# A change to a kernel

A Trainium2 kernel in Tile for eight cores. Each change is traced through the code before it is run; then its result is given, and at the end why.

## The inputs

From the reference program:

~~~python
kernel_name = 'mk_sandwich_d1_jaxref_r4_922294'
~~~

The reference program's inputs, by name, type and shape, before any split over the cores:

~~~text
L0_attn_x: bfloat16 [4, 2048, 256]
L0_attn_w_q: bfloat16 [256, 256]
L0_attn_w_k: bfloat16 [256, 256]
L0_attn_w_v: bfloat16 [256, 256]
L0_attn_w_o: bfloat16 [256, 256]
L0_attn_b_o: bfloat16 [256]
L0_ffn_gate_w: bfloat16 [8, 256]
L0_ffn_gate_b: bfloat16 [8]
L0_ffn_w1: bfloat16 [8, 512, 256]
L0_ffn_b1: bfloat16 [8, 512]
L0_ffn_w3: bfloat16 [8, 512, 256]
L0_ffn_b3: bfloat16 [8, 512]
L0_ffn_w2: bfloat16 [8, 256, 256]
L0_ffn_b2: bfloat16 [8, 256]
L0_ffn_sw1: bfloat16 [512, 256]
L0_ffn_sb1: bfloat16 [512]
L0_ffn_sw3: bfloat16 [512, 256]
L0_ffn_sb3: bfloat16 [512]
L0_ffn_sw2: bfloat16 [256, 256]
L0_ffn_sb2: bfloat16 [256]
~~~

## The kernel

This version passes the check below. Lines that stand in the diff are not repeated here, as marked.

~~~python
# ... lines 1 to 3 stand in the diff
from concourse import mybir
from concourse.kernels.custom_comms.mesh import tile_mesh_allgather_device
F32 = mybir.dt.float32
BF = mybir.dt.bfloat16
I32 = mybir.dt.int32
AF = mybir.ActivationFunctionType
OP = mybir.AluOpType
AX = mybir.AxisListType
D = 256
S = 2048
NQ = 1024
NE = 8
BIG = 3.0e38
ALL = [list(range(8))]
def input_shard_spec():
    e = ("core_a", "core_b", "hbm")
    return {
        "L0_attn_x": (("core_a", "core_b"), None, None),
        "L0_ffn_w1": (e, None, None),
        "L0_ffn_w3": (e, None, None),
        "L0_ffn_w2": (e, None, None),
# ... lines 25 to 30 stand in the diff
    i = 64 * kt + (p % 64)
    return 2 * i + np.where(p < 64, c, 1 - c)
def _masks():
    m = np.zeros((2, 128, 192), np.float32)
    for c in range(2):
        k = _key_tok(2, c)[:, None]
        t = 2 * (128 + np.arange(64))[None, :] + c
        m[c, :, 0:64] = np.where(k <= t, BIG, 0.0)
        k = _key_tok(1, c)[:, None]
        t = 2 * np.arange(128)[None, :] + c
        m[c, :, 64:192] = np.where((k <= t) | ((k < 196) & (t < 196)), BIG, 0.0)
    return m
def _consts():
    c = np.zeros((128, 257), np.float32)
    c[:, 0:128] = np.eye(128)
    for j in range(4):
        c[32 * j + 16, 128 + 32 * j:128 + 32 * j + 32] = 1.0
        c[32 * j + 16, 256] = 1.0
    return c
def kernel(tc, ins, outs):
    nc = tc.nc
    nc_v, nc_s, nc_t, nc_g = nc.vector, nc.scalar, nc.tensor, nc.gpsimd
    x_in = ins["L0_attn_x"]
    out = outs[0]
    pid = nc.partition_id()
    par = pid % 2
    opar = 1 - par
# ... lines 58 to 137 stand in the diff
            t = mp.tile([128, n], F32, name=tagp + "t")
            nc_v.tensor_scalar(ve[:], v, 1e-5, None, OP.add)
            nc_v.tensor_scalar(y[:].bitcast(I32), ve[:].bitcast(I32), 1, None, OP.logical_shift_right)
            nc_v.tensor_scalar(y[:].bitcast(I32), y[:].bitcast(I32), -1.0, 1597463007.0, OP.mult, OP.add)
            for _ in range(3):
                nc_v.scalar_tensor_tensor(t[:], y[:], -0.5, y[:], OP.mult, OP.mult)
                nc_v.tensor_tensor(t[:], t[:], ve[:], OP.mult)
                nc_v.scalar_tensor_tensor(y[:], t[:], 1.5, y[:], OP.add, OP.mult)
            return y
        def stats(srcs, tagp):
            n = len(srcs)
            bs = mp.tile([128, n, 6], F32, name=tagp + "bs")
            mv = mp.tile([128, n, 2], F32, name=tagp + "mv")
            for i, s_ in enumerate(srcs):
# ... lines 152 to 234 stand in the diff
                return wall[:, e, o_:o_ + 128]
            return wsh[:, n, dk, par_, 128 * half:128 * half + 128]
        def w2(e, fk):
# ... lines 238 to 414 stand in the diff
        tile_mesh_allgather_device(tc, ga[:, :, :], od[:, :], replica_groups=ALL)
        with tc.If(pid == 0):
# ... lines 417 to 420 stand in the diff
~~~

## The check

Each version is built for the chip and then run in the instruction-level simulator with its race detector on. The run must end, and the outputs must be finite and agree with the reference within bounds. A version can fail by a data race, a semaphore race, a deadlock, NaN or inf, wrong values, a read of memory that it has not written, or a refusal by the build. The simulator fills memory that was never written with NaN and refuses most reads of bytes that still belong to an earlier tile. Tile gives a tile its slot at its first write; tiles of one tag take their slots in the order in which the code first writes them, while other ready work may be reordered; a deadlock over slots is found when the kernel is built. The race detector takes semaphore waits and drains, with what follows from them, as order. Queue order serves between TensorE's matmuls and transposes, except in the row-tile case below; on another engine it does not order a compute instruction's write after an earlier compute instruction's read, whatever the distance. It also counts as data races, when nothing orders them, two engines on one PSUM bank and 32-partition quadrant, reads included; two matmuls from different row tiles of one tiling mode into one bank and quadrant; and two Pool instructions in which different Q7 cores both read or both write the same 16 partitions, the cores being counted from each operand's start partition. A wait on an engine's compute instruction covers its earlier compute instructions. Most reads of SBUF or PSUM bytes last written under another tensor's name are refused, padding included.

## Change 1, to the kernel above

~~~diff
--- before.py
+++ after.py
@@ -1,3 +1,4 @@
+from collections import deque
 import numpy as np
 import concourse.bass as bass
 import concourse.tile as tile
@@ -25,6 +26,10 @@
         "L0_ffn_sw1": (e, None),
         "L0_ffn_sw3": (e, None),
         "L0_ffn_sw2": (e, None),
+        "L0_ffn_b1": (e, None),
+        "L0_ffn_b3": (e, None),
+        "L0_ffn_sb1": (e,),
+        "L0_ffn_sb3": (e,),
     }
 def _key_tok(kt, c):
     p = np.arange(128)
@@ -58,80 +63,76 @@
     mask_d = nc.inline_tensor(_masks(), name="mask_c")
     const_d = nc.inline_tensor(_consts(), name="const_c")
     with tc.sbuf_pool(name="w", bufs=1) as wp, tc.sbuf_pool(name="mo", bufs=2) as mp, \
-            tc.psum_pool(name="sc", bufs=2) as scp, tc.psum_pool(name="wk", bufs=2) as wkp:
+            tc.psum_pool(name="sc", bufs=2) as scp, tc.psum_pool(name="hp", bufs=2) as hp, \
+            tc.psum_pool(name="yp", bufs=1) as yp, tc.psum_pool(name="vp", bufs=1) as vp, \
+            tc.sbuf_pool(name="pp", bufs=10) as ppool:
         tmpc = tc.sbuf_pool(name="tmp", bufs=1)
         tp = tmpc.__enter__()
-        xk = tp.tile([128, 16, D], BF, name="xk")
+        xk = wp.tile([128, 16, D], BF, name="xk")
         xv = x_in[0].rearrange("(k i two) d -> two i k d", i=64, two=2)
-        for a in range(0, 16, 4):
+        def load_x(a):
             nc.sync.dma_start(xk[0:64, a:a + 4, :], xv[bass.ds(par, 1), :, a:a + 4, :].rearrange("o i k d -> (o i) k d"))
-            nc.scalar.dma_start(xk[64:128, a:a + 4, :], xv[bass.ds(opar, 1), :, a:a + 4, :].rearrange("o i k d -> (o i) k d"))
+            nc.sync.dma_start(xk[64:128, a:a + 4, :], xv[bass.ds(opar, 1), :, a:a + 4, :].rearrange("o i k d -> (o i) k d"))
+        cst = wp.tile([128, 257], BF, name="cst")
+        nc_g.dma_start(cst[:], const_d[:, :])
+        load_x(0)
+        wn = tp.tile([128, 4, 2, D], BF, name="wn")
+        for n, k in enumerate(("w_q", "w_k", "w_v", "w_o")):
+            nc.scalar.dma_start(wn[:, n], ins["L0_attn_" + k].rearrange("(a p) d -> p a d", p=128))
+        en = tp.tile([128, 2, 4, D], BF, name="en")
+        bcol = tp.tile([128, 2, 4, 1], BF, name="bcol")
+        e2 = tp.tile([128, 2, D], BF, name="e2")
+        sn = tp.tile([64, 2, D], BF, name="sn")
+        scol = tp.tile([64, 2, 1], BF, name="scol")
+        s2 = tp.tile([32, D], BF, name="s2")
+        for n in range(2):
+            k = ("1", "3")[n]
+            ev_ = ins["L0_ffn_w" + k][0].rearrange("(a p two) d -> two p a d", p=128, two=2)
+            bv_ = ins["L0_ffn_b" + k][0].rearrange("(a p two) -> two p a", p=128, two=2)
+            sv = ins["L0_ffn_sw" + k].rearrange("(p two) d -> two p d", two=2)
+            sb_ = ins["L0_ffn_sb" + k].rearrange("(p two) -> two p", two=2)
+            for q in range(2):
+                nc.scalar.dma_start(en[:, n, 2 * q:2 * q + 2], ev_[q])
+                nc.sync.dma_start(bcol[:, n, 2 * q:2 * q + 2], bv_[q][:, :, None])
+                nc.scalar.dma_start(sn[32 * q:32 * q + 32, n], sv[q])
+                nc.sync.dma_start(scol[32 * q:32 * q + 32, n], sb_[q][:, None])
+        nc.scalar.dma_start(e2[:], ins["L0_ffn_w2"][0].rearrange("(a p) f -> p a f", p=128))
+        nc.scalar.dma_start(s2[:], ins["L0_ffn_sw2"][:, :])
+        for a in range(4, 16, 4):
+            load_x(a)
         xo = wp.tile([128, 8, D], BF, name="xo")
         xq = x_in[0].rearrange("(k i two) d -> two i k d", i=128, two=2)
-        cst = wp.tile([128, 257], BF, name="cst")
-        nc_g.dma_start(cst[:], const_d[:, :])
+        nc.sync.dma_start(xo[:], xq[bass.ds(par, 1)].rearrange("o i k d -> (o i) k d"))
         kone = wp.tile([128, 1], F32, name="kone")
         nc_v.tensor_copy(kone[:], cst[:, 256:257])
         msk = wp.tile([128, 192], BF, name="msk")
         nc_g.dma_start(msk[:], mask_d[bass.ds(par, 1), :, :].rearrange("o p f -> (o p) f"))
         ident = cst[:, 0:128]
         sel = cst[:, 128:256]
-        wn = tp.tile([128, 4, 2, D], BF, name="wn")
-        for n, k in enumerate(("w_q", "w_k", "w_v", "w_o")):
-            nc.sync.dma_start(wn[:, n], ins["L0_attn_" + k].rearrange("(a p) d -> p a d", p=128))
-        nc.sync.dma_start(xo[:], xq[bass.ds(par, 1)].rearrange("o i k d -> (o i) k d"))
-        en = tp.tile([128, 2, 4, D], BF, name="en")
-        for n, k in enumerate(("w1", "w3")):
-            ev_ = ins["L0_ffn_" + k][0].rearrange("(a p two) d -> two p a d", p=128, two=2)
-            for q in range(2):
-                nc.scalar.dma_start(en[:, n, 2 * q:2 * q + 2], ev_[q])
-        e2 = tp.tile([128, 2, D], BF, name="e2")
-        nc.scalar.dma_start(e2[:], ins["L0_ffn_w2"][0].rearrange("(a p) f -> p a f", p=128))
-        sn = tp.tile([64, 2, D], BF, name="sn")
-        for n, k in enumerate(("sw1", "sw3")):
-            sv = ins["L0_ffn_" + k].rearrange("(p two) d -> two p d", two=2)
-            nc.scalar.dma_start(sn[0:32, n], sv[0])
-            nc.scalar.dma_start(sn[32:64, n], sv[1])
-        s2 = tp.tile([32, D], BF, name="s2")
-        nc.scalar.dma_start(s2[:], ins["L0_ffn_sw2"][:, :])
         gn = tp.tile([8, D], BF, name="gn")
         nc_g.dma_start(gn[:], ins["L0_ffn_gate_w"][:, :])
         gb = wp.tile([128, 8], F32, name="gb")
         nc_g.dma_start(gb[:], ins["L0_ffn_gate_b"][None, :].to_broadcast([128, 8]))
-        bn = tp.tile([9, 2, 512], BF, name="bn")
         b2n = wp.tile([9, D], BF, name="b2n")
-        for n, k in enumerate(("b1", "b3")):
-            nc_g.dma_start(bn[0:8, n], ins["L0_ffn_" + k][:, :])
-            nc_g.dma_start(bn[8:9, n], ins["L0_ffn_s" + k][None, :])
         nc_g.dma_start(b2n[0:8], ins["L0_ffn_b2"][:, :])
         nc_g.dma_start(b2n[8:9], ins["L0_ffn_sb2"][None, :])
-        def wk(shape, dt, name):
-            return wkp.tile(shape, dt, name=name, tag="wk")
-        wqk = wp.tile([128, 2, 2, 512], BF, name="wqk")
-        nc_g.memset(wqk[:], 0.0)
-        wv = wp.tile([128, 2, D], BF, name="wv")
-        wo = wp.tile([128, 4, D], BF, name="wo")
-        won = tp.tile([128, 2, 16, 32], BF, name="won")
-        nc_g.memset(won[:], 0.0)
-        nc_v.tensor_copy(won[:, :, :, 0:16], wn[:, 3].rearrange("p a (h m) -> p a h m", m=16))
-        for n in range(3):
-            ps = wk([128, 2, 2, 128], BF, "wtp")
-            for dk in range(2):
-                for a in range(2):
-                    nc_t.transpose(ps[:, dk, a, :], wn[:, n, a, 128 * dk:128 * dk + 128], ident)
-            if n < 2:
-                for dk in range(2):
-                    nc_v.tensor_copy(wqk[:, n, dk].rearrange("p (h m) -> p h m", m=32)[:, :, 0:16],
-                                     ps[:, dk].rearrange("p a (h m) -> p (a h) m", m=16))
+        def hb(shape, dt, name):
+            return hp.tile(shape, dt, name=name, tag="h")
+        def big(shape, dt, name):
+            return scp.tile(shape, dt, name=name, tag="sc")
+        ev = [0]
+        def evac(o, i, bias=None):
+            ev[0] += 1
+            if ev[0] % 2 == 0:
+                if bias is None:
+                    nc_s.copy(o, i)
+                else:
+                    nc_s.activation(o, i, AF.Identity, bias=bias)
             else:
-                nc_v.tensor_copy(wv[:].rearrange("p a f -> p (a f)"), ps[:].rearrange("p k a f -> p (k a f)"))
-        for b in range(2):
-            ps = wk([128, 2, 2, 128], BF, "wtp2")
-            for g in range(2):
-                for a in range(2):
-                    nc_t.transpose(ps[:, g, a, :], won[:, a].rearrange("p h m -> p (h m)")[:, 128 * (2 * b + g):128 * (2 * b + g) + 128], ident)
-            nc_v.tensor_copy(wo[:, 2 * b:2 * b + 2].rearrange("p g o -> p (g o)"), ps[:].rearrange("p g a o -> p (g a o)"))
-        nc.sync.dma_start(wo[16:17, 0, :], ins["L0_attn_b_o"][None, :])
+                if bias is None:
+                    nc_v.tensor_copy(o, i)
+                else:
+                    nc_v.tensor_scalar(o, i, bias, None, OP.add)
         def rstd(v, n, tagp):
             ve = mp.tile([128, n], F32, name=tagp + "ve")
             y = mp.tile([128, n], F32, name=tagp + "y")
@@ -152,83 +153,125 @@
                 nc_v.bn_stats(bs[:, i, :], s_)
                 nc_v.bn_aggr(mv[:, i, :], bs[:, i, :])
             return mv, rstd(mv[:, :, 1], n, tagp)
-        xT = tp.tile([128, 2, S], BF, name="xT")
+        wqk = wp.tile([128, 2, 2, 512], BF, name="wqk")
+        nc_g.memset(wqk[:], 0.0)
+        wv = wp.tile([128, 2, D], BF, name="wv")
+        wo = wp.tile([128, 4, D], BF, name="wo")
+        won = tp.tile([128, 2, 16, 32], BF, name="won")
+        nc_g.memset(won[:], 0.0)
         KT = wp.tile([128, 4, S], BF, name="KT")
         QT = wp.tile([128, 4, NQ], BF, name="QT")
         V = wp.tile([128, 16, 16, 32], BF, name="V")
         nc_g.memset(V[:, :, :, 16:32], 0.0)
         nc_g.memset(V[:, :, :, 16:17], 1.0)
-        ev = [0]
-        def evac(o, i, bias=None):
-            ev[0] += 1
-            if ev[0] % 2 == 0:
-                if bias is None:
-                    nc_s.copy(o, i)
+        def prep_attn():
+            for n in (1, 0, 2):
+                ps = big([128, 2, 2, 128], BF, "wtp")
+                for dk in range(2):
+                    for a in range(2):
+                        nc_t.transpose(ps[:, dk, a, :], wn[:, n, a, 128 * dk:128 * dk + 128], ident)
+                if n < 2:
+                    for dk in range(2):
+                        evac(wqk[:, n, dk].rearrange("p (h m) -> p h m", m=32)[:, :, 0:16],
+                             ps[:, dk].rearrange("p a (h m) -> p (a h) m", m=16))
                 else:
-                    nc_s.activation(o, i, AF.Identity, bias=bias)
-            else:
-                if bias is None:
-                    nc_v.tensor_copy(o, i)
-                else:
-                    nc_v.tensor_scalar(o, i, bias, None, OP.add)
-        for a in range(0, 16, 4):
-            mv, rs = stats([xk[:, a + i, :] for i in range(4)], "l1")
-            xl = tp.tile([128, 4, D], BF, name=f"xl{(a // 4) % 2}")
+                    evac(wv[:].rearrange("p a f -> p (a f)"), ps[:].rearrange("p k a f -> p (k a f)"))
+        def prep_wo():
+            nc_v.tensor_copy(won[:, :, :, 0:16], wn[:, 3].rearrange("p a (h m) -> p a h m", m=16))
+            for b in range(2):
+                ps = hb([128, 2, 2, 128], BF, "wtp2")
+                for g in range(2):
+                    for a in range(2):
+                        nc_t.transpose(ps[:, g, a, :], won[:, a].rearrange("p h m -> p (h m)")[:, 128 * (2 * b + g):128 * (2 * b + g) + 128], ident)
+                evac(wo[:, 2 * b:2 * b + 2].rearrange("p g o -> p (g o)"), ps[:].rearrange("p g a o -> p (g a o)"))
+            nc.sync.dma_start(wo[16:17, 0, :], ins["L0_attn_b_o"][None, :])
+        def stage(a):
+            ps_ = big if a == 0 else hb
+            mv, rs = stats([xk[:, 4 * a + i, :] for i in range(4)], "l1")
+            yield
+            xl = mp.tile([128, 4, D], BF, name="xl")
             for i in range(4):
-                nc_v.tensor_scalar(xl[:, i], xk[:, a + i], mv[:, i, 0:1], rs[:, i:i + 1], OP.subtract, OP.mult)
-            for i in range(0, 4, 2):
-                ps = wk([128, 2, 2, 128], BF, "xtp")
-                for u in range(2):
-                    for dk in range(2):
-                        nc_t.transpose(ps[:, dk, u, :], xl[:, i + u, 128 * dk:128 * dk + 128], ident)
-                evac(xT[:, :, 128 * (a + i):128 * (a + i) + 256], ps[:].rearrange("p k u f -> p k (u f)"))
-            c0 = 128 * a
+                eng = nc_v if a == 0 or i % 2 else nc_g
+                eng.tensor_scalar(xl[:, i], xk[:, 4 * a + i], mv[:, i, 0:1], rs[:, i:i + 1], OP.subtract, OP.mult)
+            yield
+            xT = mp.tile([128, 2, 512], BF, name="xT")
+            ps = ps_([128, 2, 4, 128], BF, "xtp")
+            for i in range(4):
+                for dk in range(2):
+                    nc_t.transpose(ps[:, dk, i, :], xl[:, i, 128 * dk:128 * dk + 128], ident)
+            for dk in range(2):
+                evac(xT[:, dk], ps[:, dk].rearrange("p u f -> p (u f)"))
+            yield
+            c0 = 512 * a
+            xq_ = [xT[:, dk].rearrange("p (k f) -> p k f", f=128)[:, :, 0:64] for dk in range(2)]
             for g in range(4):
-                ps = wk([128, 512], F32, "kps")
-                for dk in range(2):
-                    nc_t.matmul(ps[:], wqk[:, 1, dk, 128 * g:128 * g + 128], xT[:, dk, c0:c0 + 512], start=dk == 0, stop=dk == 1)
+                ps = ps_([128, 512], F32, "kps")
+                for dk in range(2):
+                    nc_t.matmul(ps[:], wqk[:, 1, dk, 128 * g:128 * g + 128], xT[:, dk], start=dk == 0, stop=dk == 1)
                 evac(KT[:, g, c0:c0 + 512], ps[:], kone[:, 0:1])
-            for g in range(4):
-                ps = wk([128, 256], F32, "qps")
-                for dk in range(2):
-                    nc_t.matmul(ps[:], wqk[:, 0, dk, 128 * g:128 * g + 128],
-                                xT[:, dk, c0:c0 + 512].rearrange("p (k f) -> p k f", f=128)[:, :, 0:64], start=dk == 0, stop=dk == 1)
-                evac(QT[:, g, 64 * a:64 * a + 256], ps[:])
-            for u in range(0, 4, 2):
-                ps = wk([128, 2, D], F32, "vps")
+                if g % 2:
+                    yield
+            for g in range(0, 4, 2):
+                ps = ps_([128, 2, 256], F32, "qps")
                 for w in range(2):
                     for dk in range(2):
-                        nc_t.matmul(ps[:, w], xT[:, dk, c0 + 128 * (u + w):c0 + 128 * (u + w) + 128], wv[:, dk], start=dk == 0, stop=dk == 1)
-                evac(V[:, a + u:a + u + 2, :, 0:16], ps[:].rearrange("p w (h m) -> p w h m", m=16))
+                        nc_t.matmul(ps[:, w], wqk[:, 0, dk, 128 * (g + w):128 * (g + w) + 128], xq_[dk], start=dk == 0, stop=dk == 1)
+                evac(QT[:, g:g + 2, 256 * a:256 * a + 256], ps[:])
+            yield
+            for u in range(0, 4, 2):
+                ps = ps_([128, 2, D], F32, "vps")
+                for w in range(2):
+                    for dk in range(2):
+                        nc_t.matmul(ps[:, w], xT[:, dk, 128 * (u + w):128 * (u + w) + 128], wv[:, dk], start=dk == 0, stop=dk == 1)
+                evac(V[:, 4 * a + u:4 * a + u + 2, :, 0:16], ps[:].rearrange("p w (h m) -> p w h m", m=16))
+            yield
         WC = 2880
         mine = tp.tile([128, WC], BF, name="mine")
         wall = wp.tile([128, 8, WC], BF, name="wall")
-        for n in range(2):
+        wsh = wp.tile([128, 2, 2, 2, 256], BF, name="wsh")
+        gT = wp.tile([128, 2, 8], BF, name="gT")
+        def prep_experts():
+            ec0 = tp.tile([128, 2, 4], F32, name="ec0")
+            nc_v.tensor_copy(ec0[:], en[:, :, :, 0])
+            for n in range(2):
+                for t in range(4):
+                    nc_v.tensor_scalar(en[:, n, t], en[:, n, t], ec0[:, n, t:t + 1], None, OP.subtract)
+            nc_v.tensor_copy(en[:, :, :, 0:1], bcol[:])
+            sc0 = tp.tile([64, 2], F32, name="sc0")
+            nc_v.tensor_copy(sc0[:], sn[:, :, 0])
+            for n in range(2):
+                nc_v.tensor_scalar(sn[:, n], sn[:, n], sc0[:, n:n + 1], None, OP.subtract)
+            nc_v.tensor_copy(sn[:, :, 0:1], scol[:])
+            for n in range(2):
+                for dk in range(2):
+                    ps = hb([128, 4, 128], BF, "etp")
+                    for t in range(4):
+                        nc_t.transpose(ps[:, t], en[:, n, t, 128 * dk:128 * dk + 128], ident)
+                    evac(mine[:, 1024 * n + 512 * dk:1024 * n + 512 * dk + 512], ps[:].rearrange("p t f -> p (t f)"))
+            ps = hb([128, 2, 2, 128], BF, "etp2")
+            for fk in range(2):
+                for a in range(2):
+                    nc_t.transpose(ps[:, fk, a], e2[:, a, 128 * fk:128 * fk + 128], ident)
+            evac(mine[:, 2048:2560], ps[:].rearrange("p k a f -> p (k a f)"))
+            ps = hb([128, 320], BF, "etp3")
+            for n in range(2):
+                for dk in range(2):
+                    o_ = 128 * n + 64 * dk
+                    nc_t.transpose(ps[:, o_:o_ + 64], sn[:, n, 128 * dk:128 * dk + 128], ident[0:64, 0:64])
+            for fk in range(2):
+                nc_t.transpose(ps[:, 256 + 32 * fk:256 + 32 * fk + 32], s2[:, 128 * fk:128 * fk + 128], ident[0:32, 0:32])
+            evac(mine[:, 2560:2880], ps[:])
+            tile_mesh_allgather_device(tc, wall[:], mine[:], "R p f -> S p R f", replica_groups=ALL)
+        def prep_rest():
+            ps = hb([128, 2, 8], BF, "gtp")
             for dk in range(2):
-                ps = wk([128, 4, 128], BF, "etp")
-                for t in range(4):
-                    nc_t.transpose(ps[:, t], en[:, n, t, 128 * dk:128 * dk + 128], ident)
-                evac(mine[:, 1024 * n + 512 * dk:1024 * n + 512 * dk + 512], ps[:].rearrange("p t f -> p (t f)"))
-        ps = wk([128, 2, 2, 128], BF, "etp2")
-        for fk in range(2):
-            for a in range(2):
-                nc_t.transpose(ps[:, fk, a], e2[:, a, 128 * fk:128 * fk + 128], ident)
-        evac(mine[:, 2048:2560], ps[:].rearrange("p k a f -> p (k a f)"))
-        ps = wk([128, 320], BF, "etp3")
-        for n in range(2):
-            for dk in range(2):
-                o_ = 128 * n + 64 * dk
-                nc_t.transpose(ps[:, o_:o_ + 64], sn[:, n, 128 * dk:128 * dk + 128], ident[0:64, 0:64])
-        for fk in range(2):
-            nc_t.transpose(ps[:, 256 + 32 * fk:256 + 32 * fk + 32], s2[:, 128 * fk:128 * fk + 128], ident[0:32, 0:32])
-        evac(mine[:, 2560:2880], ps[:])
-        tile_mesh_allgather_device(tc, wall[:], mine[:], "R p f -> S p R f", replica_groups=ALL)
-        wsh = wp.tile([128, 2, 2, 2, 256], BF, name="wsh")
-        for n in range(2):
-            for dk in range(2):
-                for q in range(2):
-                    o_ = 2560 + 128 * n + 64 * dk + 32 * q
-                    nc_g.tensor_copy(wsh[:, n, dk, q].rearrange("p (r f) -> p r f", f=32), wall[:, :, o_:o_ + 32])
+                nc_t.transpose(ps[:, dk], gn[:, 128 * dk:128 * dk + 128], ident[0:8, 0:8])
+            nc_v.tensor_copy(gT[:], ps[:])
+            for n in range(2):
+                for dk in range(2):
+                    for q in range(2):
+                        o_ = 2560 + 128 * n + 64 * dk + 32 * q
+                        nc_g.tensor_copy(wsh[:, n, dk, q].rearrange("p (r f) -> p r f", f=32), wall[:, :, o_:o_ + 32])
         def w13(e, n, dk, par_, half):
             if e < 8:
                 o_ = 1024 * n + 512 * dk + 256 * par_ + 128 * half
@@ -238,177 +281,219 @@
             if e < 8:
                 return wall[:, e, 2048 + 256 * fk:2048 + 256 * fk + 256]
             return wall[:, :, 2816 + 32 * fk:2816 + 32 * fk + 32]
-        gT = wp.tile([128, 2, 8], BF, name="gT")
-        ps = wk([128, 2, 8], BF, "gtp")
-        for dk in range(2):
-            nc_t.transpose(ps[:, dk], gn[:, 128 * dk:128 * dk + 128], ident[0:8, 0:8])
-        nc_v.tensor_copy(gT[:], ps[:])
-        bT = wp.tile([128, 2, 2, 2, 9], F32, name="bT")
-        ps = wk([128, 2, 2, 2, 10], BF, "btp")
-        for n in range(2):
-            bv = bn[:, n].rearrange("e (h p two) -> e two h p", two=2, h=2)
-            for q in range(2):
-                for h in range(2):
-                    nc_t.transpose(ps[:, n, q, h, 0:9], bv[:, q, h], ident[0:9, 0:9])
-        nc_v.tensor_copy(bT[:].rearrange("p a b c e -> p (a b c) e"), ps[:].rearrange("p a b c e -> p (a b c) e")[:, :, 0:9])
         outt = wp.tile([128, 8, D], BF, name="outt")
-        tmpc.__exit__(None, None, None)
-        ppc = tc.sbuf_pool(name="pp", bufs=16, reuse_waits="tile")
-        ppool = ppc.__enter__()
-        def attention(q0, nq):
-            res = []
-            nkt = (q0 + nq) // 64
-            for hg in range(4):
-                slots = []
-                cur, used = [], 0
-                for kt in range(nkt):
-                    lo = max(0, 64 * kt - q0)
-                    if kt == 1 and q0 == 0:
-                        lo = 0
-                    w_ = nq - lo
-                    if used + w_ > 512:
-                        slots.append((cur, used))
-                        cur, used = [], 0
-                    cur.append((kt, lo, w_, used))
-                    used += w_
-                slots.append((cur, used))
-                banks = [(s_, j) for s_ in slots for j in range(4)]
-                units = []
-                i = 0
-                while i < len(banks):
-                    u = [banks[i]]
-                    while len(u) < 3 and i + len(u) < len(banks) and banks[i + len(u)][0][1] == u[0][0][1]:
-                        u.append(banks[i + len(u)])
-                    units.append(u)
-                    i += len(u)
-                pvl = []
-                for u in units:
-                    nb, wid = len(u), u[0][0][1]
-                    sc = scp.tile([128, 3, 512], F32, name="sc")
-                    P = ppool.tile([128, 3, 512], BF, name="P")
-                    nk = max(len(b_[0][0]) for b_ in u)
-                    for z in range(nk):
-                        for b_, (s_, j) in enumerate(u):
-                            if z < len(s_[0]):
-                                kt, lo, w_, off = s_[0][z]
-                                nc_t.matmul(sc[:, b_, off:off + w_], KT[32 * j:32 * j + 32, hg, 128 * kt:128 * kt + 128],
-                                            QT[32 * j:32 * j + 32, hg, q0 + lo:q0 + nq], start=True, stop=True)
-                    nc_s.activation(P[:, 0:nb, 0:wid], sc[:, 0:nb, 0:wid], AF.Exp, scale=0.25)
-                    done = set()
-                    for b_, (s_, j) in enumerate(u):
-                        for kt, lo, w_, off in s_[0]:
-                            pvl.append((kt, j, P, b_, lo, w_, off))
-                            if kt == 1 and q0 == 0:
-                                mo, mw = 64, 128
-                            elif 64 * kt >= q0 and not kt == 0:
-                                mo, mw = 0, 64
-                            else:
-                                continue
-                            nc_v.tensor_tensor(P[:, b_, off:off + mw], P[:, b_, off:off + mw], msk[:, mo:mo + mw], OP.min)
-                pv = wk([128, nq], F32, "pv")
-                pvl.sort(key=lambda r: (r[0], r[1]))
-                for kt, j, P, b_, lo, w_, off in pvl:
-                    nc_t.matmul(pv[32 * j:32 * j + 32, lo:nq], V[:, kt, 4 * hg + j, :], P[:, b_, off:off + w_],
-                                start=kt == 0, stop=kt == nkt - 1)
-                cs = mp.tile([128, nq], BF, name="cs")
-                nc_v.tensor_copy(cs[:], pv[:])
-                sb = wk([128, nq], F32, "sb")
-                nc_t.matmul(sb[:], sel, cs[:], start=True, stop=True)
-                rc = mp.tile([128, nq], F32, name="rc")
-                nc_v.reciprocal(rc[:], sb[:])
-                cn = mp.tile([128, nq], BF, name=f"cn{hg}")
-                nc_v.tensor_tensor(cn[:], cs[:], rc[:], OP.mult)
-                res.append(cn)
-            return res
-        def post(ctx, q0, nq):
-            T = nq // 128
+        cw_d = nc.dram_tensor("cw_d", [4, 8, 256], BF)
+        def ffn(c, ctx):
+            q0, nq, T = 256 * c, 256, 2
+            tail = c == 3
+            at = hb([128, T, D], F32, "at")
+            for t in range(T):
+                for hg in range(4):
+                    nc_t.matmul(at[:, t], ctx[hg][:, 128 * t:128 * t + 128], wo[:, hg], start=hg == 0, stop=hg == 3)
+            mv, rs = stats([at[:, t] for t in range(T)], "l2")
             x1 = mp.tile([128, T, D], F32, name="x1")
-            at = []
-            for t in range(T):
-                ps = wk([128, D], F32, "at")
-                for hg in range(4):
-                    nc_t.matmul(ps[:], ctx[hg][:, 128 * t:128 * t + 128], wo[:, hg], start=hg == 0, stop=hg == 3)
-                asb = mp.tile([128, D], F32, name=f"asb{t}")
-                nc_v.tensor_copy(asb[:], ps[:])
-                at.append(asb)
-            mv, rs = stats([a_[:] for a_ in at], "l2")
-            for t in range(T):
-                nc_v.tensor_scalar(x1[:, t], at[t][:], mv[:, t, 0:1], rs[:, t:t + 1], OP.subtract, OP.mult)
-                nc_v.tensor_tensor(x1[:, t], x1[:, t], xo[:, q0 // 128 + t], OP.add)
+            for t in range(T):
+                nc_v.tensor_scalar(x1[:, t], at[:, t], mv[:, t, 0:1], rs[:, t:t + 1], OP.subtract, OP.mult)
+            yield
+            (nc_v if tail else nc_g).tensor_tensor(x1[:], x1[:], xo[:, q0 // 128:q0 // 128 + T], OP.add)
+            yield
             mv, rs = stats([x1[:, t] for t in range(T)], "l3")
             xt = mp.tile([128, T, D], BF, name="xt")
             for t in range(T):
-                nc_v.tensor_scalar(xt[:, t], x1[:, t], mv[:, t, 0:1], rs[:, t:t + 1], OP.subtract, OP.mult)
+                (nc_v if tail else nc_g).tensor_scalar(xt[:, t], x1[:, t], mv[:, t, 0:1], rs[:, t:t + 1], OP.subtract, OP.mult)
+            yield
             xtT = mp.tile([128, 2, nq], BF, name="xtT")
-            for t in range(T):
-                ps = wk([128, 2, 128], BF, "xtps")
-                for dk in range(2):
-                    nc_t.transpose(ps[:, dk], xt[:, t, 128 * dk:128 * dk + 128], ident)
-                nc_v.tensor_copy(xtT[:, :, 128 * t:128 * t + 128], ps[:])
-            cw = mp.tile([128, T, 9], F32, name="cw")
+            ps = hb([128, 2, T, 128], BF, "xtps")
+            for t in range(T):
+                for dk in range(2):
+                    nc_t.transpose(ps[:, dk, t], xt[:, t, 128 * dk:128 * dk + 128], ident)
+            nc_v.tensor_copy(xtT[:].rearrange("p k f -> p (k f)"), ps[:].rearrange("p k t f -> p (k t f)"))
+            yield
+            lg = hb([128, T, 8], F32, "lg")
+            for t in range(T):
+                for dk in range(2):
+                    nc_t.matmul(lg[:, t], xtT[:, dk, 128 * t:128 * t + 128], gT[:, dk], start=dk == 0, stop=dk == 1)
+            nc_v.memset(xtT[0:1, 0, :], 1.0)
+            mx = mp.tile([128, T, 1], F32, name="mx")
+            pr = mp.tile([128, T, 8], F32, name="pr")
+            bi = mp.tile([128, T, 8], F32, name="bi")
+            m8 = mp.tile([128, T, 8], F32, name="m8")
+            su = mp.tile([128, T, 1], F32, name="su")
             cwb = mp.tile([128, T, 9], BF, name="cwb")
+            nc_g.memset(cwb[:, :, 8:9], 1.0)
+            nc_v.tensor_reduce(out=mx[:, :, 0], in_=lg[:], axis=AX.X, op=OP.max)
+            nc_v.tensor_tensor(pr[:], lg[:], mx[:].to_broadcast([128, T, 8]), OP.subtract)
+            nc_s.activation(pr[:], pr[:], AF.Exp)
+            nc_v.tensor_reduce(out=su[:, :, 0], in_=pr[:], axis=AX.X, op=OP.add)
+            nc_v.reciprocal(su[:], su[:])
+            nc_v.tensor_tensor(pr[:], pr[:], su[:].to_broadcast([128, T, 8]), OP.mult)
+            nc_v.tensor_tensor(bi[:], pr[:], gb[:, None, :].to_broadcast([128, T, 8]), OP.add)
+            for t in range(T):
+                nc_v.max(m8[:, t], bi[:, t])
+            nc_v.tensor_tensor(bi[:], bi[:], m8[:, :, 1:2].to_broadcast([128, T, 8]), OP.is_ge)
+            nc_v.tensor_tensor(cwb[:, :, 0:8], bi[:], pr[:], OP.mult)
+            yield
             cwT = mp.tile([9, nq], BF, name="cwT")
-            for t in range(T):
-                ps = wk([128, 8], F32, "lg")
-                for dk in range(2):
-                    nc_t.matmul(ps[:], xtT[:, dk, 128 * t:128 * t + 128], gT[:, dk], start=dk == 0, stop=dk == 1)
-                sm = mp.tile([128, 40], F32, name="sm")
-                nc_v.tensor_reduce(out=sm[:, 0:1], in_=ps[:], axis=AX.X, op=OP.max, negate=True)
-                nc_s.activation(sm[:, 8:16], ps[:], AF.Exp, bias=sm[:, 0:1], accum_out=sm[:, 1:2])
-                nc_v.reciprocal(sm[:, 2:3], sm[:, 1:2])
-                nc_v.tensor_scalar(sm[:, 8:16], sm[:, 8:16], sm[:, 2:3], None, OP.mult)
-                nc_v.tensor_tensor(sm[:, 16:24], sm[:, 8:16], gb[:], OP.add)
-                nc_v.max(sm[:, 24:32], sm[:, 16:24])
-                nc_v.scalar_tensor_tensor(cw[:, t, 0:8], sm[:, 16:24], sm[:, 25:26], sm[:, 8:16], OP.is_ge, OP.mult)
-                nc_v.memset(cw[:, t, 8:9], 1.0)
-                nc_v.tensor_copy(cwb[:, t], cw[:, t])
-                nc_v.tensor_scalar(cw[:, t], cw[:, t], 0.5, None, OP.mult)
-                ps = wk([9, 128], BF, "cwt")
-                nc_t.transpose(ps[:], cwb[:, t], ident)
-                nc_v.tensor_copy(cwT[:, 128 * t:128 * t + 128], ps[:])
-            return x1, xtT, cw, cwT
-        def expert(e, xtT, nq, ncol=None):
-            pe = mp.tile([128, 2, nq], BF, name="pe")
-            po = mp.tile([128, 2, nq], BF, name="po")
-            for half in range(2):
-                for q, dst in ((0, pe), (1, po)):
-                    ps = wk([128, 2, nq], F32, "h")
-                    for n in range(2):
+            ps = hb([9, T, 128], BF, "cwt")
+            for t in range(T):
+                nc_t.transpose(ps[:, t], cwb[:, t], ident)
+            nc_v.tensor_copy(cwT[:], ps[:].rearrange("p t f -> p (t f)"))
+            cwB = mp.tile([128, 8, nq], BF, name="cwB")
+            nc.sync.dma_start(cw_d[c], cwT[0:8, :])
+            nc.sync.dma_start(cwB[:], cw_d[c:c + 1].to_broadcast([128, 8, nq]))
+            yield
+            y = yp.tile([128, T, D], F32, name="y", tag="y")
+            for t in range(T):
+                nc_t.matmul(y[:, t], cwT[:, 128 * t:128 * t + 128], b2n[:], start=True, stop=False)
+            def down(e, a_, last):
+                for t in range(T):
+                    for fk in range(2):
+                        nc_t.matmul(y[:, t], a_[:, fk, 128 * t:128 * t + 128], w2(e, fk), start=False, stop=last and fk == 1)
+            prev = None
+            for e in (8, 0, 1, 2, 3, 4, 5, 6, 7):
+                pe = mp.tile([128, 2, 2, nq], BF, name="pe")
+                for half in range(2):
+                    h3 = hb([128, 2, nq], F32, "h3")
+                    for q in range(2):
                         for dk in range(2):
-                            nc_t.matmul(ps[:, n], w13(e, n, dk, q, half), xtT[:, dk], start=dk == 0, stop=dk == 1)
-                    h3 = mp.tile([128, nq], BF, name="h3")
-                    nc_v.tensor_scalar(h3[:], ps[:, 1], bT[:, 1, q, half, e:e + 1], None, OP.add)
-                    nc_v.scalar_tensor_tensor(dst[:, half], ps[:, 0], bT[:, 0, q, half, e:e + 1], h3[:], OP.add, OP.mult)
-            g = mp.tile([128, 2, nq], BF, name="g")
-            nc_v.tensor_scalar(g[:], pe[:], 7.0, None, OP.min)
-            th = mp.tile([128, 2, nq], BF, name="th")
-            nc_s.activation(th[:], g[:], AF.Tanh, scale=0.851)
-            nc_v.tensor_scalar(po[:], po[:], 7.0, -7.0, OP.min, OP.max)
-            nc_v.scalar_tensor_tensor(g[:], po[:], 1.0, g[:], OP.add, OP.mult)
-            nc_v.scalar_tensor_tensor(g[:], th[:], 1.0, g[:], OP.add, OP.mult)
-            return g
-        def moe(x1, xtT, cw, cwT, q0, nq):
-            T = nq // 128
-            acc = mp.tile([128, T, D], F32, name="acc")
-            for t in range(T):
-                ps = wk([128, D], F32, "b2")
-                nc_t.matmul(ps[:], cwT[:, 128 * t:128 * t + 128], b2n[:], start=True, stop=True)
-                nc_v.tensor_copy(acc[:, t], ps[:])
-            for e in (8, 0, 1, 2, 3, 4, 5, 6, 7):
-                a_ = expert(e, xtT, nq)
-                for t in range(T):
-                    ps = wk([128, D], F32, "y")
-                    for fk in range(2):
-                        nc_t.matmul(ps[:], a_[:, fk, 128 * t:128 * t + 128], w2(e, fk), start=fk == 0, stop=fk == 1)
-                    nc_v.scalar_tensor_tensor(acc[:, t], ps[:], cw[:, t, e:e + 1], acc[:, t], OP.mult, OP.add)
-            mv, rs = stats([acc[:, t] for t in range(T)], "l4")
-            for t in range(T):
-                nc_v.tensor_scalar(acc[:, t], acc[:, t], mv[:, t, 0:1], rs[:, t:t + 1], OP.subtract, OP.mult)
-                nc_v.tensor_tensor(outt[:, q0 // 128 + t], acc[:, t], x1[:, t], OP.add)
+                            nc_t.matmul(h3[:, q], w13(e, 1, dk, q, half), xtT[:, dk], start=dk == 0, stop=dk == 1)
+                    h1 = hb([128, 2, nq], F32, "h1")
+                    for q in range(2):
+                        for dk in range(2):
+                            nc_t.matmul(h1[:, q], w13(e, 0, dk, q, half), xtT[:, dk], start=dk == 0, stop=dk == 1)
+                    hs = mp.tile([128, 2, nq], BF, name="hs")
+                    nc_s.copy(hs[:], h3[:])
+                    nc_v.tensor_tensor(pe[:, :, half], h1[:], hs[:], OP.mult)
+                    if half == 0 and prev is not None:
+                        down(*prev, False)
+                    if half == 0:
+                        yield
+                nc_v.tensor_scalar(pe[:], pe[:], 7.0, None, OP.min)
+                th = mp.tile([128, 2, nq], BF, name="th")
+                nc_s.activation(th[:], pe[:, 0], AF.Tanh, scale=0.851)
+                nc_v.tensor_scalar(pe[:, 1], pe[:, 1], -7.0, 1.0, OP.max, OP.add)
+                nc_g.tensor_tensor(pe[:, 0], pe[:, 0], pe[:, 1], OP.mult)
+                if e < 8:
+                    nc_v.tensor_scalar(th[:], th[:], 1.0, 0.5, OP.add, OP.mult)
+                    nc_g.tensor_tensor(th[:], th[:], cwB[:, e:e + 1, :].to_broadcast([128, 2, nq]), OP.mult)
+                else:
+                    nc_v.tensor_scalar(th[:], th[:], 1.0, 0.5, OP.add, OP.mult)
+                aa = mp.tile([128, 2, nq], BF, name="aa")
+                nc_v.tensor_tensor(aa[:], th[:], pe[:, 0], OP.mult)
+                prev = (e, aa)
+                yield
+            down(*prev, True)
+            mv, rs = stats([y[:, t] for t in range(T)], "l4")
+            ln = mp.tile([128, T, D], F32, name="ln")
+            for t in range(T):
+                nc_v.tensor_scalar(ln[:, t], y[:, t], mv[:, t, 0:1], rs[:, t:t + 1], OP.subtract, OP.mult)
+            (nc_v if tail else nc_g).tensor_tensor(outt[:, q0 // 128:q0 // 128 + T], ln[:], x1[:], OP.add)
+            yield
+        FFN_STEPS = 6 + 18 + 1
+        units = []
         for c in range(4):
-            ctx = attention(256 * c, 256)
-            r = post(ctx, 256 * c, 256)
-            moe(*r, 256 * c, 256)
+            if c == 0:
+                us = [[(0, 0, 256, 0)], [(1, 0, 256, 0)], [(2, 128, 128, 0), (3, 192, 64, 128)]]
+            else:
+                us = [[(kt, 0, 256, 0)] for kt in range(4 * c + 1)]
+                us += [[(4 * c + 1, 64, 192, 0), (4 * c + 3, 192, 64, 192)], [(4 * c + 2, 128, 128, 0)]]
+            for hg in range(4):
+                for n, u in enumerate(us):
+                    units.append((c, hg, u, n == 0, n == len(us) - 1))
+        def mask(P, c, u):
+            kt = u[0][0]
+            if c == 0 and kt == 0 or kt < 4 * c:
+                return
+            f = P[:].rearrange("p b s f -> p (b s) f")
+            if kt == 1 and c == 0:
+                nc_v.tensor_tensor(f[:, :, 0:128], f[:, :, 0:128], msk[:, None, 64:192].to_broadcast([128, 4, 128]), OP.min)
+                return
+            for _, _, _, off in u:
+                nc_v.tensor_tensor(f[:, :, off:off + 64], f[:, :, off:off + 64], msk[:, None, 0:64].to_broadcast([128, 4, 64]), OP.min)
+        pvt = [None]
+        ctxs = {}
+        def pv(c, hg, u, first, last, P):
+            if first:
+                pvt[0] = vp.tile([128, 2, 256], F32, name="pv", tag="pv")
+            t = pvt[0]
+            for n, (kt, lo, w_, off) in enumerate(u):
+                for j in range(4):
+                    nc_t.matmul(t[32 * j:32 * j + 32, 0, lo:256], V[:, kt, 4 * hg + j, :], P[:, j % 2, j // 2, off:off + w_],
+                                start=first, stop=last and n == len(u) - 1)
+            if last:
+                cs = mp.tile([128, 256], BF, name="cs")
+                nc_v.tensor_copy(cs[:], t[:, 0])
+                nc_t.matmul(t[:, 1], sel, cs[:], start=True, stop=True)
+                rc = mp.tile([128, 256], F32, name="rc")
+                nc_v.reciprocal(rc[:], t[:, 1])
+                cn = mp.tile([128, 256], BF, name=f"cn{hg}")
+                (nc_v if c == 3 and hg == 3 else nc_g).tensor_tensor(cn[:], cs[:], rc[:], OP.mult)
+                ctxs.setdefault(c, []).append(cn)
+                if hg == 3:
+                    bgq.append(ffn(c, ctxs[c]))
+        bgq = deque()
+        def bg(n):
+            while n > 0 and bgq:
+                if next(bgq[0], StopIteration) is StopIteration:
+                    bgq.popleft()
+                else:
+                    n -= 1
+        prep_attn()
+        s0 = stage(0)
+        next(s0)
+        next(s0)
+        next(s0)
+        prep_experts()
+        for _ in s0:
+            pass
+        prep_wo()
+        tmpc_done = [False]
+        pend = []
+        st = None
+        nper = {c: 0 for c in range(4)}
+        for c_, *_ in units:
+            nper[c_] += 1
+        credit, qcredit = 0.0, 0.0
+        rate = FFN_STEPS * 3 / ((nper[1] + nper[2] + nper[3]) / 2)
+        for i, (c, hg, u, first, last) in enumerate(units):
+            if hg == 0 and first:
+                if st is not None:
+                    for _ in st:
+                        pass
+                if c < 3:
+                    st = stage(c + 1)
+                    qrate = 7.0 / (nper[c] / 2 - 2)
+                    qcredit = 0.0
+                if c == 1:
+                    prep_rest()
+            sc = big([128, 2, 2, 256], F32, "sc")
+            P = ppool.tile([128, 2, 2, 256], BF, name="P")
+            wid = sum(b_[2] for b_ in u)
+            for kt, lo, w_, off in u:
+                for j in range(4):
+                    nc_t.matmul(sc[:, j % 2, j // 2, off:off + w_], KT[32 * j:32 * j + 32, hg, 128 * kt:128 * kt + 128],
+                                QT[32 * j:32 * j + 32, hg, 256 * c + lo:256 * c + 256], start=True, stop=True)
+            nc_s.activation(P[:, :, :, 0:wid], sc[:, :, :, 0:wid], AF.Exp, scale=0.25)
+            mask(P, c, u)
+            pend.append((c, hg, u, first, last, P))
+            if i % 2 == 1:
+                if len(pend) >= 6:
+                    for p_ in pend[:4]:
+                        pv(*p_)
+                    pend = pend[4:]
+                qcredit += qrate
+                while qcredit >= 1 and st is not None:
+                    qcredit -= 1
+                    if next(st, StopIteration) is StopIteration:
+                        st = None
+                if c > 0:
+                    credit += rate
+                    k = int(credit)
+                    credit -= k
+                    bg(k)
+        for p_ in pend:
+            pv(*p_)
+        bg(1000)
         od = nc.dram_tensor("od", [128, 8 * D], BF)
         ga = nc.dram_tensor("ga", [8, 128, 8 * D], BF)
         nc.sync.dma_start(od[:, :], outt[:].rearrange("p k d -> p (k d)"))
@@ -417,4 +502,4 @@
             for r in range(8):
                 ov = out[r // 2].rearrange("(k p two) d -> two p k d", p=128, two=2)[r % 2]
                 (nc.sync if r % 2 == 0 else nc.scalar).dma_start(ov, ga[r].rearrange("p (k d) -> p k d", d=D))
-        ppc.__exit__(None, None, None)
+        tmpc.__exit__(None, None, None)
~~~

### Trace

1. The diff, in order.
 - Imports `deque`; shards `b1`, `b3`, `sb1`, `sb3` per core.
 - PSUM pools become `sc` (2 bufs), `hp` (2), `yp` (1), `vp` (1); `pp` holds 10 buffers; `tmpc` stays open to the end.
 - Loads are reordered; biases now go to `bcol` and `scol`.
 - `prep_attn`, `prep_wo`, `stage`, `prep_experts` and `prep_rest` become functions or generators with tags `h` and `sc`.
 - `ffn` is a generator: one accumulator `y`, and combine weights broadcast through DRAM `cw_d`.
 - Attention: `units`, `mask`, `pv`, and score tile `sc` of [128, 2, 2, 256] with j placed by `j % 2, j // 2`.
 - The tail releases `tmpc`.

2. PSUM space. `sc` is 2*2*256*4 = 4096 bytes, two banks, times 2 bufs = 4. The `h` tiles are at most 2*256*4 = 2048 bytes, one bank each, so 2. `y` takes one and `pv` one. The total is 8 of 8 banks, which fits.

3. SBUF space, bytes per partition, small tiles padded to 32.
 - `wp`: xk 8192, cst 544, xo 4096, kone 32, msk 384, gb 32, b2n 512, wqk 4096, wv 1024, wo 2048, KT 16384, QT 8192, V 16384, wall 46080, wsh 4096, gT 32, outt 4096 = 116224.
 - `tp`: 4096+4096+32+1024+1024+32+512+512+2048+5760+32+32 = 19200.
 - `pp`: 10*2048 = 20480.
 - `mp`: large tiles 23552 plus about 1120 small, doubled, 49344.
 The sum is 205248 against about 208 KiB. It fits with about 7.5 KiB left.

4. Can slots deadlock? `pend` holds at most 6 `P` tiles against 10 buffers: at i=5 six are pending, four are consumed, two remain; at i=9 it is six again. `pv` allocates on `first` and finishes reading on `last` before the next allocation. In `ffn`, `h3` and `h1` are both consumed before the next `yield`, so another generator's `h` tile meets freed slots. `cn0` of chunk 3 reuses the slot of chunk 1. Rate is 75/66 = 1.136 steps per pair; after c=1 (14 pairs) and c=2 (22 pairs) about 40 steps are out, past step 25, so `ffn(1)` has already read its `cn` tiles. No cycle appears.

5. Engine legality. Pool operands are `xl`, `xk`, `x1`, `xo`, `pe`, `th`, `cwB`, `cs`, `rc`: all SBUF. VectorE `tensor_tensor(pe[:, :, half], h1[:], hs[:], OP.mult)` has one PSUM input, since `hs` is SBUF. Nothing is refused here.

6. Does the bias in column 0 preserve the result? `en` loses its column 0 value in every column, which is harmless against a zero-mean normalized row; column 0 then becomes the bias, and `nc_v.memset(xtT[0:1, 0, :], 1.0)` supplies the one. The gate matmuls `lg` read `xtT` in code order before that memset, and Tile tracks the write after read. The values hold up to rounding.

7. Score matmuls. The lines are
 `nc_t.matmul(sc[:, j % 2, j // 2, off:off + w_], KT[32 * j:32 * j + 32, hg, ...], QT[32 * j:32 * j + 32, ...], start=True, stop=True)`.
 Take the first unit, c=0, hg=0, u=[(0,0,256,0)]. The strides are 2048 bytes for `j % 2` and 1024 for `j // 2`.
 - j=0: operands at partitions 0..31, bank 0, bytes 0..1023.
 - j=1: partitions 32..63, bank 1, bytes 0..1023.
 - j=2: partitions 64..95, bank 0, bytes 1024..2047.
 - j=3: partitions 96..127, bank 1, bytes 1024..2047.
 Every output spans all 128 partitions, so all four quadrants.

8. Are j=0 and j=2 in conflict? The row position follows the operands' start partition: rows 0 and 64, each K=32 and M=128, thus one tiling mode with different row tiles. Both write bank 0 in every quadrant. The Trainium skill's PSUM page states that different row tiles may not access one bank at the same time, that software must synchronize them, and that two such writes raise a collision. The TensorE page adds that matmuls in distinct row groups run concurrently, starting about 4 ns apart. Does anything order them? Both are on TensorE in one loop with only j=1 between; no other engine is waited on. Tile gives two TensorE instructions queue order only, and that does not serve across row tiles. Nothing closes it.

9. Was this so before? The removed code kept `banks = [(s_, j) ...]` with each bank `b_` holding one j, so only the same row tile shared a bank. The new index puts j=0 with j=2 and j=1 with j=3. In a middle unit, c=1 with [(5,64,192,0),(7,192,64,192)], the same pairs share banks; so does the last unit, c=3, kt=14, width 128. It holds on every unit.

10. PV matmuls. K is 128, outputs are at partitions 32j, so these are column tiles of one row position, and they write disjoint quadrants. The `sel` matmul writes `t[:, 1]` of the same bank after `t[:, 0]` has been read into `cs`, since it consumes `cs`. That closes.

11. The accumulator `y` is [128, 2, 256] fp32, one bank. The two `nc_t.matmul(y[:, t], ..., b2n[:], start=True, stop=False)` run with both groups open. The t=1 start clears the bits of the whole bank, including those of `y[:, 0]`; the first `down` matmul on `y[:, 0]` with `start=False` then overwrites. The `b2` term of the first 128 tokens is lost. On the values alone, whether that exceeds the bounds depends on the size of `b2`, which is not printed. It would be met after the first score unit.

12. `cw_d` is written from `cwT[0:8, :]` and read back on the same queue; both are Tile accesses to a DRAM tensor, so the dependency gets a wait. `ga` and `od` are unchanged.

13. Weighing. The build sums fit and no slot cycle was found. The row-tile conflict of step 8 occurs at the first score unit, on every schedule, and the detector counts it as a data race. The `y` fault is later. The forecast is a data race on a PSUM bank.

Verdict before the run: it fails with a data race (chance of passing: 6 in 100).

### Result

The version failed with a data race.

~~~text
concourse.bass_interp.WorkerRaceCondition: Worker process crashed during simulation: 1 (exit code 1), 2 (exit code 1), 3 (exit code 1), 4 (exit code 1), 5 (exit code 1), 6 (exit code 1), 7 (exit code 1), 8 (exit code 1)
Worker 1 raised bass_rust.PsumBankConflict: PSUM bank conflict (core 0): PE WRITE(sc_371) and the earlier PE WRITE(sc_371) both use PSUM bank 0, partitions 0-31, and nothing orders them: the earlier instruction is PE instruction #158 and engine PE is only synchronized with PE instructions through #148. PSUM collision: two Tensor Engine matmuls from different row tiles (stationary operands at SBUF partitions 0 and 64, tiling mode 32x128) write the same PSUM bank quadrant (partitions 0-127 and 0-127) without ordering. The PE array runs different row tiles of one tiling mode concurrently; on trn2 [cut]
Prior Instruction I-373 :  PE Matmult wait:S[Activation_88]>=11 out=[dt.float32@sc_371_set:[[1024, 128], [1, 256]]] in=[dt.bfloat16@QT_185_set:[[4096, 32], [1, 256]], dt.bfloat16@KT_184_set:[[8192, 32], [1, 128]]] start_tensor_calc=True stop_tensor_calc=True tile_size=(32, 128) tile_position=(0, 0) ldweights=False  layer=timed_kernel
Current Instruction I-375 :  PE Matmult out=[dt.float32@sc_371_set+256:[[1024, 128], [1, 256]]] in=[dt.bfloat16@QT_185_set+262144:[[4096, 32], [1, 256]], dt.bfloat16@KT_184_set+524288:[[8192, 32], [1, 128]]] start_tensor_calc=True stop_tensor_calc=True tile_size=(32, 128) tile_position=(64, 0) ldweights=False  layer=timed_kernel
Prior Instruction Traceback:
File "kernel.py", line 474, in kernel
nc_t.matmul(sc[:, j % 2, j // 2, off:off + w_], KT[32 * j:32 * j + 32, hg, 128 * kt:128 * kt + 128],
~~~

## Trying a fix

Step 8 found this: instructions I-373 and I-375 write `sc_371` in bank 0 as row tiles 0 and 64 of mode 32x128, synchronized only through #148. A repair can give each bank one row tile. Step 11's second start on `y` is mended too.

~~~diff
--- before.py
+++ after.py
@@ -345,5 +345,5 @@
             y = yp.tile([128, T, D], F32, name="y", tag="y")
             for t in range(T):
-                nc_t.matmul(y[:, t], cwT[:, 128 * t:128 * t + 128], b2n[:], start=True, stop=False)
+                nc_t.matmul(y[:, t], cwT[:, 128 * t:128 * t + 128], b2n[:], start=t == 0, stop=False)
             def down(e, a_, last):
                 for t in range(T):
@@ -401,17 +401,16 @@
                 for n, u in enumerate(us):
                     units.append((c, hg, u, n == 0, n == len(us) - 1))
-        def mask(P, c, u):
+        def mask(P, s, c, u):
             kt = u[0][0]
             if c == 0 and kt == 0 or kt < 4 * c:
                 return
-            f = P[:].rearrange("p b s f -> p (b s) f")
             if kt == 1 and c == 0:
-                nc_v.tensor_tensor(f[:, :, 0:128], f[:, :, 0:128], msk[:, None, 64:192].to_broadcast([128, 4, 128]), OP.min)
+                nc_v.tensor_tensor(P[:, :, s, 0:128], P[:, :, s, 0:128], msk[:, None, 64:192].to_broadcast([128, 2, 128]), OP.min)
                 return
             for _, _, _, off in u:
-                nc_v.tensor_tensor(f[:, :, off:off + 64], f[:, :, off:off + 64], msk[:, None, 0:64].to_broadcast([128, 4, 64]), OP.min)
+                nc_v.tensor_tensor(P[:, :, s, off:off + 64], P[:, :, s, off:off + 64], msk[:, None, 0:64].to_broadcast([128, 2, 64]), OP.min)
         pvt = [None]
         ctxs = {}
-        def pv(c, hg, u, first, last, P):
+        def pv(c, hg, u, first, last, P, s):
             if first:
                 pvt[0] = vp.tile([128, 2, 256], F32, name="pv", tag="pv")
@@ -419,5 +418,5 @@
             for n, (kt, lo, w_, off) in enumerate(u):
                 for j in range(4):
-                    nc_t.matmul(t[32 * j:32 * j + 32, 0, lo:256], V[:, kt, 4 * hg + j, :], P[:, j % 2, j // 2, off:off + w_],
+                    nc_t.matmul(t[32 * j:32 * j + 32, 0, lo:256], V[:, kt, 4 * hg + j, :], P[j // 2][:, j % 2, s, off:off + w_],
                                 start=first, stop=last and n == len(u) - 1)
             if last:
@@ -467,15 +466,24 @@
                 if c == 1:
                     prep_rest()
-            sc = big([128, 2, 2, 256], F32, "sc")
-            P = ppool.tile([128, 2, 2, 256], BF, name="P")
-            wid = sum(b_[2] for b_ in u)
-            for kt, lo, w_, off in u:
-                for j in range(4):
-                    nc_t.matmul(sc[:, j % 2, j // 2, off:off + w_], KT[32 * j:32 * j + 32, hg, 128 * kt:128 * kt + 128],
-                                QT[32 * j:32 * j + 32, hg, 256 * c + lo:256 * c + 256], start=True, stop=True)
-            nc_s.activation(P[:, :, :, 0:wid], sc[:, :, :, 0:wid], AF.Exp, scale=0.25)
-            mask(P, c, u)
-            pend.append((c, hg, u, first, last, P))
             if i % 2 == 1:
+                pair = units[i - 1:i + 1]
+                wid = [sum(b_[2] for b_ in r_[2]) for r_ in pair]
+                Ps = []
+                for z in range(2):
+                    sc = big([128, 2, 2, 256], F32, "sc")
+                    P = ppool.tile([128, 2, 2, 256], BF, name="P")
+                    for s in range(2):
+                        hg_, u_ = pair[s][1], pair[s][2]
+                        for kt, lo, w_, off in u_:
+                            for j in (2 * z, 2 * z + 1):
+                                nc_t.matmul(sc[:, j % 2, s, off:off + w_], KT[32 * j:32 * j + 32, hg_, 128 * kt:128 * kt + 128],
+                                            QT[32 * j:32 * j + 32, hg_, 256 * c + lo:256 * c + 256], start=True, stop=True)
+                    for b0, b1 in (((0, 2),) if wid[0] == wid[1] else ((0, 1), (1, 2))):
+                        nc_s.activation(P[:, :, b0:b1, 0:wid[b0]], sc[:, :, b0:b1, 0:wid[b0]], AF.Exp, scale=0.25)
+                    for s in range(2):
+                        mask(P, s, c, pair[s][2])
+                    Ps.append(P)
+                for s in range(2):
+                    pend.append((*pair[s], Ps, s))
                 if len(pend) >= 6:
                     for p_ in pend[:4]:
~~~

Each `sc` bank now holds one `j` for two consecutive units, so its writers share a row tile; slot reuse waits for the `Exp` reads. Unit counts 12, 28, 44 and 60 are even, so no pair crosses a chunk. PSUM stays at 8 banks and at most 6 `P` tiles stay pending against 10 buffers. Unequal widths get separate `Exp` calls, avoiding unwritten columns. The remaining risks are the rounding of the folded bias and faults that the early stop hid. Chance of passing: 70 in 100.

The patched version stopped with an error in the simulator.

~~~text
concourse.bass_interp.WorkerFailure: Worker process crashed during simulation: 1 (exit code 1), 2 (exit code 1), 3 (exit code 1), 4 (exit code 1), 5 (exit code 1), 6 (exit code 1), 7 (exit code 1), 8 (exit code 1)
Worker 1 raised RuntimeError: I-1861: start=False matmul into y_1027 outside an open accumulation group in that PSUM bank (none started, already stopped, or the data belongs to another group): missing start=True?
(The other workers' errors are in this exception's `raised`, and on stderr.)
~~~

### A second try, on top of the first

The first fault is gone; a flaw of the first patch now shows. I-1861 is a `start=False` matmul into `y_1027` outside an open group. The first patch opened a group only on `y[:, 0]` with `start=t == 0`; the `b2n` matmul for t=1 then came with `start=False` on columns that no group had opened, so it is the likely I-1861. The chip would overwrite there, but the check wants an open group. Change 1 set this off by putting both halves of `y` into one bank, where a second start clears the first half's bits. A repair has to open one group over all 512 columns and close it only after the last product of t=1. A zero matmul over `y[:]` does the first; a spare bank for a split does not exist.

~~~diff
--- before.py
+++ after.py
@@ -283,4 +283,6 @@
             return wall[:, :, 2816 + 32 * fk:2816 + 32 * fk + 32]
         outt = wp.tile([128, 8, D], BF, name="outt")
+        zz = wp.tile([1, 512], BF, name="zz")
+        nc_g.memset(zz[:], 0.0)
         cw_d = nc.dram_tensor("cw_d", [4, 8, 256], BF)
         def ffn(c, ctx):
@@ -344,10 +346,11 @@
             yield
             y = yp.tile([128, T, D], F32, name="y", tag="y")
-            for t in range(T):
-                nc_t.matmul(y[:, t], cwT[:, 128 * t:128 * t + 128], b2n[:], start=t == 0, stop=False)
+            nc_t.matmul(y[:].rearrange("p t d -> p (t d)"), zz[:, 0:128], zz[:], start=True, stop=False)
+            for t in range(T):
+                nc_t.matmul(y[:, t], cwT[:, 128 * t:128 * t + 128], b2n[:], start=False, stop=False)
             def down(e, a_, last):
                 for t in range(T):
                     for fk in range(2):
-                        nc_t.matmul(y[:, t], a_[:, fk, 128 * t:128 * t + 128], w2(e, fk), start=False, stop=last and fk == 1)
+                        nc_t.matmul(y[:, t], a_[:, fk, 128 * t:128 * t + 128], w2(e, fk), start=False, stop=last and t == T - 1 and fk == 1)
             prev = None
             for e in (8, 0, 1, 2, 3, 4, 5, 6, 7):
~~~

The zero matmul writes and opens all 512 columns, so every later product adds onto a defined value inside one group, and the single stop comes last in the code. Partial-width products and a partial-width stop already ran in `pv` for chunk 0. The new tile takes 1024 bytes of the roughly 7.5 KiB left. What remains is the accuracy of the bias folded into column 0 and any fault in the later chunks. Chance of passing: 77 in 100.

The patched version passed the check.

The run confirms that the patched version passes the check; it was not run on a chip. It cures both faults, but splits each unit's four row tiles over two score tiles. "on columns that no group had opened" is no ground for the error: the open group is looked for by bank and quadrant, and `y[:, 0]` had opened one there. "so it is the likely I-1861" is false. Tiles and instructions share one count, as `sc_371` and I-373 in the first message show, so the `b2n` products come directly after `y_1027`, near 1028 and 1029, and I-1861 is a much later product. "has to open one group over all 512 columns" claims a need that the passing run does not show, since the zero matmul and the later stop went in together.

## Why change 1 failed

Two rules decide the case. The PSUM page of the Trainium skill says that different row tiles of one mode may not write one bank and quadrant unordered; queue order does not serve. The old code was protected by `banks = [(s_, j) ...]`, which gave each bank one j. The hazard is real on trn2: the page measured error 1004 for this pairing at four or more fp32 columns, and here there are 256.

The second rule concerns `y`. A start clears the bits of its whole bank, so with both halves of `y` open together only the first matmul there may carry it, which `start=t == 0` did. The stop was left behind: `stop=last and fk == 1` closed the bank's group on `y[:, 0]`, while the last products of `y[:, 1]` still had to come with `start=False`. That fits the "already stopped" of the second message. Adding `t == T - 1` puts the stop on the last product of all. This part of the repair serves the check only: by the same PSUM page a stop has no observable effect on trn2, so the first patch's single start had already mended `y` for a chip. The old code gave each expert's result for each `t` its own tile and summed in `acc`, so it never kept two halves open.

The trace in hindsight. Step 8 decided it, on the banks and strides of step 7. Recounted: 8 banks, 205248 bytes, 66 pairs and 75/66 all hold. Step 5's list of Pool operands leaves out others, such as `xt`, `ln`, `outt` and `wall`, which are SBUF tiles as well.

Step 11's second fault is real by the skill's zero-region rule. The patched version does not have it, because the zero matmul carries the only start on `y`. Its effect on the values was not run with the two starts in place, because the race came first. Step 11 looked at the starts alone; the stops needed the same look, since the t=0 stop comes before the last products of t=1.

Step 12 rested on a guess that Tile orders the `cw_d` write and read-back; those lines stand unchanged in the patched version, which passed.

To carry over. When a change repacks row-tiled matmuls, such as K=32 ones with operands at different 32-partition starts, into fewer PSUM banks, compute each output's bank: two row tiles of one mode writing one bank and quadrant need an order that the TensorE queue does not give. Where two accumulations share a bank and quadrant and are open together, a start may stand only on the first matmul there, and the check wants the stop only on the last. Accumulations in different quadrants of one bank, as in `pv`, may each have their own start.
